# A change to a kernel

A Trainium2 kernel in raw Bass. Each change is traced through the code before it is run; then its result is given, and at the end why.

## The inputs

From the reference program:

~~~python
kernel_name = 'mk_gnn_resnorm_d4_gnn_r16_723f54'
~~~

The reference program's inputs, by name, type and shape:

~~~text
x: float32 [6250, 128]
src: int32 [100000]
dst: int32 [100000]
edge_attr_4: float32 [100000, 4]
edge_attr_8: float32 [100000, 8]
edge_weight: float32 [100000]
L0_gnn_l1_Wl: float32 [128, 128]
L0_gnn_l1_bl: float32 [128]
L0_gnn_l1_Wr: float32 [128, 128]
L0_gnn_l1_br: float32 [128]
L0_gnn_l1_att: float32 [128]
L0_gnn_l1_Wres: float32 [128, 128]
L0_gnn_l1_bias: float32 [128]
L0_gnn_l2_Wl: float32 [128, 128]
L0_gnn_l2_bl: float32 [128]
L0_gnn_l2_Wr: float32 [128, 128]
L0_gnn_l2_br: float32 [128]
L0_gnn_l2_att: float32 [128]
L0_gnn_l2_Wres: float32 [128, 128]
L0_gnn_l2_bias: float32 [128]
L1_gnn_W1: float32 [257, 128]
L1_gnn_b1: float32 [128]
L1_gnn_W2: float32 [128, 128]
L1_gnn_b2: float32 [128]
L1_gnn_U1: float32 [256, 128]
L1_gnn_c1: float32 [128]
L1_gnn_U2: float32 [128, 128]
L1_gnn_c2: float32 [128]
L2_gnn_W1_s: float32 [32, 32]
L2_gnn_W1_v: float32 [32, 32]
L2_gnn_mW0: float32 [8, 64]
L2_gnn_mb0: float32 [64]
L2_gnn_mW1: float32 [64, 64]
L2_gnn_mb1: float32 [64]
L2_gnn_mW2: float32 [64, 128]
L2_gnn_mb2: float32 [128]
L2_gnn_W2_s: float32 [64, 64]
L2_gnn_W2_v: float32 [64, 32]
L2_gnn_Ws_s: float32 [32, 32]
L2_gnn_Ws_v: float32 [32, 32]
L3_gnn_W1_w: float32 [128, 128]
L3_gnn_W1_b: float32 [128]
~~~

## The kernel

This version passes the check below. Parts that the changes do not touch are left out, as marked.

~~~python
from contextlib import ExitStack
import concourse.bass as bass
from concourse import mybir
P = 128
NODES = 6250
EDGES = 100000
D = 128
WINDOWS = -(-NODES // P)
NPAD = WINDOWS * P
GROUP = 4
UNROLL = 8
STEP = GROUP * UNROLL
# ... lines 13 to 37 left out
def run_groups(eng, groups, stages):
    last = max(lag for entry in stages for lag, _ in (entry if isinstance(entry, list) else [entry]))
    def step(place):
        for entry in stages:
            if isinstance(entry, list):
                for j in range(GROUP):
                    for lag, f in entry:
                        if place(lag):
                            f(*place(lag), j)
            elif place(entry[0]):
                entry[1](*place(entry[0]))
# ... lines 49 to 77 left out
    def sb(name, shape, dt=F32):
        return ctx.enter_context(nc.sbuf_tensor(name, shape, dt))
# ... lines 80 to 91 left out
    t.same = {x: sb(f"same_{x}", [P, TABLE]) for x in "AB"}
# ... lines 93 to 125 left out
def prepare_schedule(nc, t, x, src, dst, edge_weight, edge_attr_4, edge_attr_8):
    with nc.cleanup_on_exit(), ExitStack() as ctx:
        def sem(name):
            return nc.alloc_semaphore("ps" + "_" + name)
        def sb(name, shape, dt=F32):
            return ctx.enter_context(nc.sbuf_tensor("ps_" + name, shape, dt))
# ... lines 132 to 149 left out
        tiles = sb("tiles", [P, WINDOWS])
# ... lines 151 to 282 left out
        def sb(name, shape, dt=F32):
            return ctx.enter_context(nc.sbuf_tensor("pt_" + name, shape, dt))
# ... lines 285 to 292 left out
        last = sb("last", [P, BLOCKS, P])
# ... lines 294 to 297 left out
        bank = ctx.enter_context(nc.psum_tensor("pt_bank", [P, 4, 512], F32))
# ... lines 299 to 406 left out
    _, tiles = nc.values_load_multi_w_load_instructions(
        t.last_tile[sched][0:1, b * BATCH:(b + 1) * BATCH], engines=[mybir.EngineType.SP], min_val=0,
        max_val=(TILES_A if sched == "A" else TILES_B) - 1)
# ... lines 410 to 413 left out
def attention_nodes(nc, t, layer, Wl, bl, Wr, br, Wres, bias):
    with nc.cleanup_on_exit(), ExitStack() as ctx:
        def sem(name):
            return nc.alloc_semaphore(f"an{layer}" + "_" + name)
        def sb(name, shape, dt=F32):
            return ctx.enter_context(nc.sbuf_tensor(f"an{layer}_" + name, shape, dt))
# ... lines 420 to 430 left out
        s_w = sem("s_w")
# ... lines 432 to 442 left out
        with nc.Block() as block:
            @block.sync
            def _(sp):
                for i, m in enumerate((Wl, Wr, Wres)):
                    sp.dma_start(W[:, i, :], m).then_inc(s_w, 16)
                for i, v in enumerate((bl, br, bias)):
# ... lines 449 to 522 left out
def attention_sweep(nc, t, layer, att):
    groups = TILES_A // GROUP
    C = D + 1
    E = GROUP * P
    with nc.cleanup_on_exit(), ExitStack() as ctx:
        def sem(name):
            return nc.alloc_semaphore(f"as{layer}" + "_" + name)
        def sb(name, shape, dt=F32):
            return ctx.enter_context(nc.sbuf_tensor(f"as{layer}_" + name, shape, dt))
        def ps(name, shape):
            return ctx.enter_context(nc.psum_tensor(f"as{layer}_" + name, shape, F32))
# ... lines 534 to 536 left out
        dst_row = sb("dst_row", [P, 4, E])
        hot_t = sb("hot_t", [P, 4, GROUP, P])
        masked = sb("masked", [P, 2, GROUP, P])
        leaky = sb("leaky", [P, 2, E])
# ... lines 541 to 550 left out
        z = ps("z", [P, 2, E])
        score = ps("score", [P, 2, GROUP, P])
        turned = ps("turned", [P, 2, GROUP, P])
        total = ps("total", [P, 2, 512])
# ... lines 555 to 576 left out
        with nc.Block() as block:
# ... lines 578 to 581 left out
            def _(sp):
                sp.dma_start(att_col[:, :], att.rearrange("(p o) -> p o", o=1)).then_inc(s_att, 16)
                def stage(g, q, r):
# ... lines 585 to 587 left out
                    sp.dma_start(dst_row[:, q % 4, :], t.dst_rows["A"].rearrange("(g j) e -> g (j e)", j=GROUP)[bass.ds(g, 1)]
                                 .to_broadcast([P, E])).then_inc(s_window[q % 4], 16)
# ... lines 590 to 593 left out
            def _(act):
# ... lines 595 to 601 left out
                def outside_t(g, q, r):
                    wait(act, s_hot, g + 1)
                    wait(act, s_exps, g - 1)
                    act.activation(masked[:, q % 2], hot_t[:, q % 4], ACT.Copy, scale=BIG, bias=-BIG).then_inc(s_outside, 1)
# ... lines 606 to 609 left out
                def exps_g(g, q, r):
# ... lines 611 to 614 left out
                    for j in range(GROUP):
                        last = act.activation(weight_t[:, q % 2, j, :], masked[:, q % 2, j, :], ACT.Exp, bias=minus_max[:, q % 4, j:j + 1])
# ... lines 617 to 723 left out
        last = pe.transpose(bank[:, w // 4, (w % 4) * P:(w % 4 + 1) * P], source[:, w, :], t.ident[:, :])
# ... lines 725 to 728 left out
def max_nodes(nc, t, W1, b1):
    with nc.cleanup_on_exit(), ExitStack() as ctx:
        def sem(name):
            return nc.alloc_semaphore("mn_" + name)
        def sb(name, shape, dt=F32):
            return ctx.enter_context(nc.sbuf_tensor("mn_" + name, shape, dt))
        W = sb("W", [P, 2, P])
        bias = sb("bias", [P, P])
# ... lines 737 to 747 left out
        s_w = sem("s_w")
# ... lines 749 to 760 left out
        with nc.Block() as block:
            @block.sync
            def _(sp):
                sp.dma_start(W[:, :, :], W1[0:2 * D, :].rearrange("(k p) n -> p k n", p=P)).then_inc(s_w, 16)
                sp.dma_start(bias[:, :], row(b1)).then_inc(s_w, 16)
# ... lines 766 to 792 left out
            def _(dve):
                step = Chain(dve, s_dve)
                dve.wait_ge(s_w, 32)
                def products(b):
                    p = b % 2
                    wait(dve, s_out[p], 32 * (b // 2))
                    for w in range(BATCH):
# ... lines 800 to 802 left out
                        dve.tensor_tensor(O[:, p, w, D:], prod[:, n % 4, D:2 * D], bias[:, :], ALU.add).then_inc(s_o, 1)
# ... lines 804 to 840 left out
def max_sweep(nc, t, W1, W2):
    groups = TILES_B // GROUP
    E = GROUP * P
    with nc.cleanup_on_exit(), ExitStack() as ctx:
        def sem(name):
            return nc.alloc_semaphore("ms_" + name)
        def sb(name, shape, dt=F32):
            return ctx.enter_context(nc.sbuf_tensor("ms_" + name, shape, dt))
        def ps(name, shape):
            return ctx.enter_context(nc.psum_tensor("ms_" + name, shape, F32))
# ... lines 851 to 853 left out
        dst_row = sb("dst_row", [P, 4, E])
        seg_row = sb("seg_row", [P, UNROLL, E])
        ew_row = sb("ew_row", [1, 4, E])
        W1c = sb("W1c", [1, D])
        W2_sb = sb("W2", [P, D])
        hot_t = sb("hot_t", [P, 2, GROUP, P])
        hidden_sb = sb("hidden", [P, 2, E])
        running = sb("running", [P, 2, E])
# ... lines 862 to 865 left out
        hidden = ps("hidden_ps", [P, 2, E])
        message = ps("message", [P, 2, E])
        turned = ps("turned", [P, 2, E])
        total = ps("total", [P, 2, GROUP, P])
        s_w = sem("s_w")
# ... lines 871 to 889 left out
        with nc.Block() as block:
# ... lines 891 to 894 left out
            def _(sp):
                sp.dma_start(W1c[:, :], W1[2 * D:2 * D + 1, :]).then_inc(s_w, 16)
                sp.dma_start(W2_sb[:, :], W2).then_inc(s_w, 16)
# ... lines 898 to 905 left out
            def _(act):
# ... lines 907 to 910 left out
                def rows_g(g, q, r):
# ... lines 912 to 915 left out
                    for out, table in ((dst_row[:, k], t.dst_rows["B"]), (seg_row[:, q], t.seg_rows)):
                        act.dma_start(out, table.rearrange("(g j) e -> g (j e)", j=GROUP)[bass.ds(g, 1)]
                                      .to_broadcast([P, E])).then_inc(s_window[k], 16)
# ... lines 919 to 929 left out
            def _(pe):
                pe.wait_ge(s_w, 32)
                def message_g(g, q, r):
                    wait(pe, s_relu, g + 1)
                    wait(pe, s_running, g - 1)
                    pe.matmul(message[:, q % 2, :], W2_sb[:, :], hidden_sb[:, q % 2, :], start=True, stop=True).then_inc(s_message, 1)
# ... lines 936 to 961 left out
            def _(dve):
                dve.memset(running[:, 1, E - 1:E], 0.0)
# ... lines 964 to 973 left out
                def running_g(g, q, r):
# ... lines 975 to 977 left out
                    dve.tensor_tensor_scan(running[:, q % 2, :], seg_row[:, q, :], message[:, q % 2, :],
                                           running[:, (q - 1) % 2, E - 1:E], ALU.add, ALU.max).then_inc(s_running, 1)
# ... lines 980 to 997 left out
def update_nodes(nc, t, b2, U1, c1, U2, c2, W1_s, W1_v, Ws_s, Ws_v):
    inv = 1.0 / 32 ** 0.5
    with nc.cleanup_on_exit(), ExitStack() as ctx:
        def sem(name):
            return nc.alloc_semaphore("un_" + name)
        def sb(name, shape, dt=F32):
            return ctx.enter_context(nc.sbuf_tensor("un_" + name, shape, dt))
# ... lines 1005 to 1024 left out
        s_zero = sem("s_zero")
        s_w = sem("s_w")
# ... lines 1027 to 1048 left out
        with nc.Block() as block:
            @block.gpsimd
            def _(pool):
                pool.memset(WP[:, :, :], 0.0).then_inc(s_zero, 1)
            @block.sync
            def _(sp):
# ... lines 1055 to 1059 left out
                sp.wait_ge(s_zero, 1)
# ... lines 1061 to 1116 left out
                    dve.wait_ge(s_used, b + 1)
                    normalise(dve, step, y[:, p], stats, square[:, :, :], s_var, s_sd, b + 1)
                    dve.engine_nop().then_inc(s_y, 1)
                def products(b):
                    p = b % 2
                    wait(dve, s_out[p], 32 * (b // 2))
                    for w in range(BATCH):
                        n = b * BATCH + w
                        dve.wait_ge(s_prod, n + 1)
                        dve.tensor_copy(O[:, p, w, :], right[:, n % 2, 0:2 * D]).then_inc(s_o, 1)
                run_batches([(0, aggregate), (2, products), (1, residual)])
            @block.scalar
            def _(act):
                def inputs(b):
                    act.wait_ge(s_deg, b + 1)
                    act.activation(deg[:, 1, :], deg[:, 0, :], ACT.Sqrt).then_inc(s_root, 1)
                    act.wait_ge(s_turn, b + 1)
                    copy_batch(act, inT[:, 0], left[:, 0:2])
                    copy_batch(act, inT[:, 1], left[:, 2:4]).then_inc(s_int, 1)
                def hidden(b):
                    act.wait_ge(s_hid, b + 1)
                    act.activation(hidT[:, 0:4, :].rearrange("p w n -> p (w n)"), right[:, 0, :], ACT.Relu, bias=c1_col[:, :])
                    act.activation(hidT[:, 4:7, :].rearrange("p w n -> p (w n)"), right[:, 1, 0:3 * P], ACT.Relu,
                                   bias=c1_col[:, :]).then_inc(s_hidt, 1)
                def root(b):
                    act.wait_ge(s_var, b + 1)
                    act.activation(stats[:, 2, :], stats[:, 1, :], ACT.Sqrt).then_inc(s_sd, 1)
                    act.wait_ge(s_turn2, b + 1)
                    copy_batch(act, yT, left[:, 0:2]).then_inc(s_yt, 1)
                run_batches([(0, inputs), (0, hidden), (1, root)])
            @block.tensor
            def _(pe):
                pe.wait_ge(s_w, 16 * WLOADS)
                pe.wait_ge(s_scaled, 1)
                def turn_in(b):
                    pe.wait_ge(s_agg, b + 1)
                    wait(pe, s_yt, b - 1)
                    turn_batch(pe, t, left[:, 0:2], x1[:, b % 2])
                    turn_batch(pe, t, left[:, 2:4], agg).then_inc(s_turn, 1)
                def products(b):
                    for w in range(BATCH):
                        n = b * BATCH + w
                        wait(pe, s_o, n - 1)
                        if w < 2:
                            wait(pe, s_hidt, b + 2 if b + 2 <= NBATCH else NBATCH)
                        pe.matmul(right[:, n % 2, 0:2 * D], yT[:, w, :], WP[:, :, :].rearrange("p k n -> p (k n)"),
                                  start=True, stop=True).then_inc(s_prod, 1)
                def hidden(b):
                    pe.wait_ge(s_int, b + 1)
                    wait(pe, s_o, (b - 1) * BATCH)
                    for c, n in ((0, 4), (1, 3)):
                        for k in range(2):
                            last = pe.matmul(right[:, c, 0:n * P], U1_sb[:, k, :],
                                             inT[:, k, 4 * c:4 * c + n, :].rearrange("p w n -> p (w n)"), start=(k == 0), stop=(k == 1))
                    last.then_inc(s_hid, 1)
                def turn_out(b):
                    pe.wait_ge(s_y, b + 1)
                    wait(pe, s_int, min(b + 2, NBATCH))
                    turn_batch(pe, t, left[:, 0:2], y[:, b % 2]).then_inc(s_turn2, 1)
                def update(b):
                    pe.wait_ge(s_hidt, b + 1)
                    wait(pe, s_used, b)
                    for w in range(BATCH):
                        last = pe.matmul(right[:, 2 + w // 4, (w % 4) * P:(w % 4 + 1) * P], hidT[:, w, :], U2_sb[:, :], start=True, stop=True)
                    last.then_inc(s_upd, 1)
                def product_inputs_ready(b):
                    pe.wait_ge(s_yt, b + 1)
                run_batches([(0, turn_in), (2, product_inputs_ready), (2, products), (0, hidden), (1, turn_out), (0, update)])
def equi_sweep(nc, t, mW0, mb0, mW1, mb1, mW2, mb2):
    groups = TILES_B // GROUP
    E = GROUP * P
    M = 2 * D
    U = 32
    HID = 64
    with nc.cleanup_on_exit(), ExitStack() as ctx:
        def sem(name):
            return nc.alloc_semaphore("es_" + name)
        def sb(name, shape, dt=F32):
            return ctx.enter_context(nc.sbuf_tensor("es_" + name, shape, dt))
        def ps(name, shape):
# ... lines 1197 to 1210 stand in the diff
        dots = sb("dots", [P, 2, GROUP, 3, U])
        dot = sb("dot", [P, 2, GROUP, U])
        apart = sb("apart", [P, GROUP, P])
        pick = sb("pick", [P, 4, GROUP, P])
# ... lines 1215 to 1221 stand in the diff
        s_w = sem("s_w")
        s_zero = sem("s_zero")
        s_init = sem("s_init")
        s_tick = sem("s_tick")
        s_pace = sem("s_pace")
        s_index = sem("s_index")
        s_gathered = [sem(f"s_gathered{q}") for q in range(UNROLL)]
        s_radial = sem("s_radial")
        s_turned = sem("s_turned")
        s_radial_t = sem("s_radial_t")
        s_h0 = sem("s_h0")
        s_hid0 = sem("s_hid0")
        s_h1 = sem("s_h1")
        s_hid1 = sem("s_hid1")
        s_weights = sem("s_weights")
        s_scaled = sem("s_scaled")
        s_pick = sem("s_pick")
        s_q = sem("s_q")
        s_apart = sem("s_apart")
        s_dots = sem("s_dots")
        s_dot = sem("s_dot")
        s_msg = sem("s_msg")
        s_total = sem("s_total")
        s_acc = sem("s_acc")
        s_stored = [sem(f"s_stored{q}") for q in range(4)]
# ... lines 1247 to 1263 stand in the diff
                    sp.dma_start(t.slab_equi[bass.ds(g * GROUP, GROUP)].rearrange("j p c -> p j c"), acc[:, q % 4]).then_inc(s_stored[q % 4], 16)
                run_groups(sp, groups, [(0, store)])
                for q in range(4):
# ... lines 1267 to 1273 stand in the diff
                    act.activation(radial[:, q % 2], t.ea8[:, bass.ds(g * GROUP, GROUP), :], ACT.Copy).then_inc(s_radial, 1)
                def radial_t_g(g, q, r):
                    wait(act, s_turned, g + 1)
                    wait(act, s_h0, g - 1)
                    act.activation(radial_t[:, q % 2, :], radial_ps[:, q % 2, 0:P], ACT.Copy).then_inc(s_radial_t, 1)
# ... lines 1279 to 1285 stand in the diff
                    act.activation(hid1[0:HID, q % 2, :], h1[:, :], ACT.Silu, bias=b1[:, :]).then_inc(s_hid1, 1)
                def scaled_g(g, q, r):
                    wait(act, s_gathered[q], 16 * GROUP * (r + 1))
                    wait(act, s_msg, g - 3)
                    for j in range(GROUP):
                        last = act.activation(scaled[:, q % 4, j, :], rows[:, q, j, :], ACT.Copy,
                                              scale=t.ea4[:, bass.ds(g * GROUP + j, 1), 0])
                    last.then_inc(s_scaled, 1)
                def pick_g(g, q, r):
                    wait(act, s_total, 2 * (g - 3))
                    wait(act, s_pick, g)
                    for j in range(GROUP):
                        last = act.activation(apart[:, j, :], t.iota_f[:, :], ACT.Square, scale=-1.0,
                                              bias=t.dstrel["B"][:, bass.ds(g * GROUP + j, 1)])
                    last.then_inc(s_apart, 1)
                    wait(act, s_apart, g + 1)
                    act.activation(pick[:, q % 4], apart[:, :, :], ACT.Relu, scale=-1.0, bias=t.ones[:, 0:1]).then_inc(s_pick, 1)
# ... lines 1303 to 1309 stand in the diff
                    wait(pe, s_radial_t, g - 1)
                    pe.transpose(radial_ps[:, q % 2, 0:P], radial[:, q % 2].rearrange("p j k -> p (j k)"), t.ident[:, :]).then_inc(s_turned, 1)
# ... lines 1312 to 1331 stand in the diff
                    wait(pe, s_msg, g + 1)
                    wait(pe, s_acc, GROUP * g - 2)
                    for j in (0, 1):
                        last = pe.matmul(total[:, j, :], pick[:, q % 4, j, :], msg[:, q % 4, j, :], start=True, stop=True)
                    last.then_inc(s_total, 1)
                def total_second(g, q, r):
                    wait(pe, s_acc, GROUP * g)
                    for j in (2, 3):
                        last = pe.matmul(total[:, j, :], pick[:, q % 4, j, :], msg[:, q % 4, j, :], start=True, stop=True)
                    last.then_inc(s_total, 1)
                run_groups(pe, groups, [(6, total_second), (0, turn_g), (1, h0_g), (2, h1_g), (3, weights_g), (5, total_first)])
            @block.vector
            def _(dve):
                dve.memset(hid1[HID:, :, :], 1.0)
                dve.memset(acc[:, 3, GROUP - 1, :], 0.0).then_inc(s_init, 1)
                dve.wait_ge(s_init, 1)
                def part(g, q, i):
                    return w[:, q % 2, :, i * U:(i + 1) * U]
                def msg_g(g, q, r, j):
                    k = q % 2
                    m = q % 4
                    sh = t.ea4[:, bass.ds(g * GROUP, GROUP), 1:4].unsqueeze(3).to_broadcast([P, GROUP, 3, U])
                    vectors = rows[:, q, :, U:].rearrange("p j (d u) -> p j d u", d=3)
                    if j == 0:
                        wait(dve, s_gathered[q], 16 * GROUP * (r + 1))
                        wait(dve, s_weights, g + 1)
                        wait(dve, s_dot, 2 * (g - 1))
                        dve.tensor_tensor(dots[:, k], vectors, sh, ALU.mult).then_inc(s_dots, 1)
                        dve.tensor_tensor(q_s[:, k], part(g, q, 2), rows[:, q, :, 0:U], ALU.mult).then_inc(s_q, 1)
                    elif j == 1:
                        wait(dve, s_dots, g + 1)
                        dve.tensor_tensor(dot[:, k], dots[:, k, :, 0, :], dots[:, k, :, 1, :], ALU.add).then_inc(s_dot, 1)
                        wait(dve, s_scaled, g + 1)
                        wait(dve, s_total, 2 * (g - 3))
                        dve.tensor_tensor(msg[:, m, :, 0:U], part(g, q, 0), scaled[:, m, :, 0:U], ALU.mult)
                    elif j == 2:
                        wait(dve, s_dot, 2 * g + 1)
                        dve.tensor_tensor(dot[:, k], dot[:, k], dots[:, k, :, 2, :], ALU.add).then_inc(s_dot, 1)
                        wait(dve, s_q, g + 1)
                        dve.tensor_tensor(msg[:, m, :, 2 * U:5 * U].rearrange("p j (d u) -> p j d u", d=3),
                                          q_s[:, k].unsqueeze(2).to_broadcast([P, GROUP, 3, U]), sh, ALU.mult)
                    else:
                        wait(dve, s_dot, 2 * g + 2)
                        dve.tensor_tensor(msg[:, m, :, U:2 * U], part(g, q, 1), dot[:, k], ALU.mult)
                        dve.tensor_tensor(msg[:, m, :, 5 * U:].rearrange("p j (d u) -> p j d u", d=3),
                                          part(g, q, 3).unsqueeze(2).to_broadcast([P, GROUP, 3, U]),
                                          scaled[:, m, :, U:].rearrange("p j (d u) -> p j d u", d=3), ALU.mult).then_inc(s_msg, 1)
                def acc_g(g, q, r, j):
                    wait(dve, s_total, 2 * g + 1 + j // 2)
                    wait(dve, s_stored[q % 4], 16 * uses(q, r, 4))
                    before = acc[:, q % 4, j - 1, :] if j else acc[:, (q - 1) % 4, GROUP - 1, :]
                    wait(dve, s_acc, g * GROUP + j)
                    dve.scalar_tensor_tensor(out=acc[:, q % 4, j, :], in0=before, scalar=t.same["B"][:, bass.ds(g * GROUP + j, 1)],
                                             in1=total[:, j, :], op0=ALU.mult, op1=ALU.add).then_inc(s_acc, 1)
                run_groups(dve, groups, [[(6, acc_g), (4, msg_g)]])
def equi_nodes(nc, t, W2_s, W2_v):
    U = 32
    C = D + 1
    SILU_C = 1.6790524
    with nc.cleanup_on_exit(), ExitStack() as ctx:
        def sem(name):
            return nc.alloc_semaphore("en_" + name)
        def sb(name, shape, dt=F32):
            return ctx.enter_context(nc.sbuf_tensor("en_" + name, shape, dt))
        WB = sb("WB", [P, 2, 5 * U])
        acc = sb("acc", [P, 3, BATCH, 2 * D])
        skip = sb("skip", [P, 3, BATCH, D])
        x2 = sb("x2", [P, 3, BATCH, D])
        accT = sb("accT", [P, 2, BATCH, P])
        G = sb("G", [P, BATCH, 5 * U])
        gates = sb("gates", [P, BATCH, 2 * U])
        y = sb("y", [P, 2, BATCH, D])
        square = sb("square", [P, BATCH, D])
        stats = sb("stats", [P, 5, BATCH])
        O = sb("O", [P, 2, BATCH, C])
        turned = ctx.enter_context(nc.psum_tensor("en_turned", [P, 4, 512], F32))
        prod = ctx.enter_context(nc.psum_tensor("en_prod", [P, 4, 512], F32))
        s_zero = sem("s_zero")
        s_w = sem("s_w")
        s_in = [sem(f"s_in{p}") for p in range(3)]
# ... lines 1412 to 1426 left out
        with nc.Block() as block:
            @block.gpsimd
            def _(pool):
                pool.memset(WB[:, :, :], 0.0).then_inc(s_zero, 1)
            @block.sync
            def _(sp):
                sp.wait_ge(s_zero, 1)
# ... lines 1434 to 1490 left out
            def _(act):
# ... lines 1492 to 1496 left out
                def gates_and_root(b):
# ... lines 1498 to 1500 left out
                    act.activation(gates[:, :, :], G[:, :, 0:2 * U], ACT.Silu).then_inc(s_gates, 1)
# ... lines 1502 to 1526 left out
        def sb(name, shape, dt=F32):
            return ctx.enter_context(nc.sbuf_tensor("ns_" + name, shape, dt))
# ... lines 1529 to 1581 left out
def norm_nodes(nc, t, W1_w, W1_b, out):
    C = D + 1
    with nc.cleanup_on_exit(), ExitStack() as ctx:
        def sem(name):
            return nc.alloc_semaphore("nn_" + name)
        def sb(name, shape, dt=F32):
            return ctx.enter_context(nc.sbuf_tensor("nn_" + name, shape, dt))
        W = sb("W", [P, P])
        WT = sb("WT", [P, P])
        bias = sb("bias", [P, D])
# ... lines 1592 to 1602 left out
        s_w = sem("s_w")
# ... lines 1604 to 1619 left out
        with nc.Block() as block:
            @block.sync
            def _(sp):
                sp.dma_start(W[:, :], W1_w).then_inc(s_w, 16)
                sp.dma_start(bias[:, :], row(W1_b)).then_inc(s_w, 16)
# ... lines 1625 to 1646 left out
            def _(pool):
                pool.wait_ge(s_w, 32)
                for b in range(NBATCH):
                    pool.wait_ge(s_in[b % 3], 16 * (BATCH + 1) * (b // 3 + 1))
                    wait(pool, s_used, b - 1)
                    pool.tensor_tensor(r[:, b % 2], x3[:, b % 3], bcast_mid(bias[:, :], BATCH), ALU.add).then_inc(s_biased, 1)
# ... lines 1653 to 1707 left out
def graph_layers(nc, a, out):
    with ExitStack() as ctx:
# ... lines 1710 to 1715 left out
        for i in range(2):
            attention_nodes(nc, t, i, *layer(f"L0_gnn_l{i + 1}", "Wl bl Wr br Wres bias"))
            attention_sweep(nc, t, i, a[f"L0_gnn_l{i + 1}_att"])
        max_nodes(nc, t, *layer("L1_gnn", "W1 b1"))
        max_sweep(nc, t, *layer("L1_gnn", "W1 W2"))
        update_nodes(nc, t, *layer("L1_gnn", "b2 U1 c1 U2 c2"), *layer("L2_gnn", "W1_s W1_v Ws_s Ws_v"))
        equi_sweep(nc, t, *layer("L2_gnn", "mW0 mb0 mW1 mb1 mW2 mb2"))
# ... lines 1723 to 1751 left out
~~~

## The check

Each version is built for the chip and then run in the instruction-level simulator with its race detector on. The run must end, and the outputs must be finite and agree with the reference within bounds. A version can fail by a data race, a semaphore race, a deadlock, NaN or inf, wrong values, a read of memory that it has not written, or a refusal by the build. The simulator fills memory that was never written with NaN and refuses most reads of bytes that still belong to an earlier tile.

## Change 1, to the kernel above

~~~diff
--- before.py
+++ after.py
@@ -1197,14 +1197,14 @@
             return ctx.enter_context(nc.psum_tensor("es_" + name, shape, F32))
         slots = sb("slots", [P, UNROLL, GROUP], I32)
         rows = sb("rows", [P, UNROLL, GROUP, D])
-        W0 = sb("W0", [GROUP * 8, GROUP, HID])
-        W1_sb = sb("W1", [HID, HID])
+        W0 = sb("W0", [GROUP * 8, 2, 2, HID])
+        W1_sb = sb("W1", [2 * HID, 2, HID])
         W2_sb = sb("W2", [HID + 1, D])
-        b0 = sb("b0", [HID, 1])
+        b0 = sb("b0", [2 * HID, 1])
         b1 = sb("b1", [HID, 1])
         radial = sb("radial", [P, 2, GROUP, 8])
         radial_t = sb("radial_t", [GROUP * 8, 2, P])
-        hid0 = sb("hid0", [HID, 2, E])
+        hid0 = sb("hid0", [2 * HID, 2, E // 2])
         hid1 = sb("hid1", [HID + 1, 2, E])
         scaled = sb("scaled", [P, 4, GROUP, D])
         q_s = sb("q_s", [P, 2, GROUP, U])
@@ -1215,7 +1215,7 @@
         msg = sb("msg", [P, 4, GROUP, M])
         acc = sb("acc", [P, 4, GROUP, M])
         radial_ps = ps("radial_ps", [GROUP * 8, 2, 512])
-        h0 = ps("h0", [HID, 512])
+        h0 = ps("h0", [P, 512])
         h1 = ps("h1", [HID, 512])
         w = ps("w", [P, 2, GROUP, D])
         total = ps("total", [P, GROUP, M])
@@ -1247,17 +1247,19 @@
         with nc.Block() as block:
             @block.gpsimd
             def _(pool):
-                pool.memset(W0[:, :, :], 0.0).then_inc(s_zero, 1)
+                pool.memset(W0[:, :, :, :], 0.0).then_inc(s_zero, 1)
+                pool.memset(W1_sb[:, :, :], 0.0).then_inc(s_zero, 1)
                 gather_rows(pool, t, "B", groups, t.sv, D, slots, rows, s_msg, 1, s_index, s_gathered, s_tick)
             @block.sync
             def _(sp):
-                sp.wait_ge(s_zero, 1)
+                sp.wait_ge(s_zero, 2)
                 for j in range(GROUP):
-                    sp.dma_start(W0[8 * j:8 * j + 8, j, :], mW0).then_inc(s_w, 16)
-                sp.dma_start(W1_sb[:, :], mW1).then_inc(s_w, 16)
+                    sp.dma_start(W0[8 * j:8 * j + 8, j // 2, j % 2, :], mW0).then_inc(s_w, 16)
+                for i in range(2):
+                    sp.dma_start(W1_sb[i * HID:(i + 1) * HID, i, :], mW1).then_inc(s_w, 16)
+                    sp.dma_start(b0[i * HID:(i + 1) * HID, :], mb0.rearrange("(p o) -> p o", o=1)).then_inc(s_w, 16)
                 sp.dma_start(W2_sb[0:HID, :], mW2).then_inc(s_w, 16)
                 sp.dma_start(W2_sb[HID:, :], mb2.rearrange("(o n) -> o n", o=1)).then_inc(s_w, 16)
-                sp.dma_start(b0[:, :], mb0.rearrange("(p o) -> p o", o=1)).then_inc(s_w, 16)
                 sp.dma_start(b1[:, :], mb1.rearrange("(p o) -> p o", o=1)).then_inc(s_w, 16)
                 def store(g, q, r):
                     wait(sp, s_acc, GROUP * (g + 1))
@@ -1267,7 +1269,7 @@
                     sp.wait_ge(s_stored[q], 16 * groups // 4)
             @block.scalar
             def _(act):
-                act.wait_ge(s_w, 16 * 9)
+                act.wait_ge(s_w, 16 * 11)
                 act.wait_ge(s_init, 1)
                 def radial_g(g, q, r):
                     wait(act, s_turned, g - 1)
@@ -1279,7 +1281,7 @@
                 def hid0_g(g, q, r):
                     wait(act, s_h0, g + 1)
                     wait(act, s_h1, g - 1)
-                    act.activation(hid0[:, q % 2, :], h0[:, :], ACT.Silu, bias=b0[:, :]).then_inc(s_hid0, 1)
+                    act.activation(hid0[:, q % 2, :], h0[:, 0:2 * P], ACT.Silu, bias=b0[:, :]).then_inc(s_hid0, 1)
                 def hid1_g(g, q, r):
                     wait(act, s_h1, g + 1)
                     wait(act, s_weights, g - 1)
@@ -1303,7 +1305,7 @@
                 run_groups(act, groups, [(0, radial_g), (2, hid0_g), (1, radial_t_g), (3, hid1_g), (3, scaled_g), (4, pick_g)])
             @block.tensor
             def _(pe):
-                pe.wait_ge(s_w, 16 * 9)
+                pe.wait_ge(s_w, 16 * 11)
                 pe.wait_ge(s_init, 1)
                 def turn_g(g, q, r):
                     wait(pe, s_radial, g + 1)
@@ -1312,20 +1314,24 @@
                 def h0_g(g, q, r):
                     wait(pe, s_radial_t, g + 1)
                     wait(pe, s_hid0, g)
-                    for j in range(GROUP):
-                        last = pe.matmul(h0[:, j * P:(j + 1) * P], W0[:, j, :], radial_t[:, q % 2, :], start=True, stop=True)
+                    for c in range(2):
+                        last = pe.matmul(h0[:, c * P:(c + 1) * P], W0[:, c, :, :].rearrange("k i n -> k (i n)"), radial_t[:, q % 2, :], start=True, stop=True)
                     last.then_inc(s_h0, 1)
                 def h1_g(g, q, r):
                     wait(pe, s_hid0, g + 1)
                     wait(pe, s_hid1, g)
                     pe.sem_inc(s_pace, 1)
-                    pe.matmul(h1[:, :], W1_sb[:, :], hid0[:, q % 2, :], start=True, stop=True).then_inc(s_h1, 1)
+                    for i in range(2):
+                        last = pe.matmul(h1[:, i * 2 * P:(i + 1) * 2 * P], W1_sb[:, i, :],
+                                         hid0[:, q % 2, :], start=True, stop=True)
+                    last.then_inc(s_h1, 1)
                 def weights_g(g, q, r):
                     wait(pe, s_hid1, g + 1)
                     wait(pe, s_msg, g - 1)
                     pe.sem_inc(s_pace, 1)
                     for j in range(GROUP):
-                        last = pe.matmul(w[:, q % 2, j, :], hid1[:, q % 2, j * P:(j + 1) * P], W2_sb[:, :], start=True, stop=True)
+                        place = (2 * (j % 2) + j // 2) * P
+                        last = pe.matmul(w[:, q % 2, j, :], hid1[:, q % 2, place:place + P], W2_sb[:, :], start=True, stop=True)
                     last.then_inc(s_weights, 1)
                 def total_first(g, q, r):
                     wait(pe, s_pick, g + 1)
~~~

### Trace

1. The hunks, in order.
   - Tiles: `W0` becomes [32, 2, 2, 64], `W1_sb` [128, 2, 64], `b0` [128, 1], and `hid0` [128, 2, 256].
   - PSUM: `h0` grows from [64, 512] to [128, 512].
   - Pool: the `W0` memset gets a fourth index. A second memset of `W1_sb` also increments `s_zero`.
   - SP: waits for `s_zero` 2. The `W0` loads are re-indexed, `W1_sb` and `b0` are each loaded twice, and the single `b0` load goes.
   - ACT: the `s_w` threshold becomes `16 * 11`, and `hid0_g` reads `h0[:, 0:2 * P]`.
   - PE: the threshold becomes `16 * 11`. `h0_g` issues two matmuls instead of four, `h1_g` two instead of one, and `weights_g` reads column `place` of `hid1`.

2. Space. In PSUM, per partition: `radial_ps` is 2*512*4 = 4096 B, `h0` 2048, `h1` 2048, `w` 2*4*128*4 = 4096, `total` 4*256*4 = 4096. The sum is 16384 B, exactly the eight banks. `h0` gained partitions, not bytes per partition, so the sum is unchanged. In SBUF, `W0` stays at 1024 B, `W1_sb` goes from 256 to 512 and `hid0` from 4096 to 2048. The net is a fall.

3. `s_zero`. The only printed increments are the two Pool memsets, one each, and the only printed wait is `sp.wait_ge(s_zero, 2)`. The value 2 needs both, whichever core or memset ends first. `gather_rows(...)` is passed `s_msg`, `s_index`, `s_gathered` and `s_tick`, not `s_zero`, so its own Pool work cannot meet this wait. The two memsets write different tensors, so the Trainium skill's warning that consecutive Pool instructions are not a barrier between Q7 cores has nothing to act on.

4. The weight loads.
   - For j = 0, 1, 2, 3, `W0[8 * j:8 * j + 8, j // 2, j % 2, :]` gives rows 0-7 at (0,0), 8-15 at (0,1), 16-23 at (1,0) and 24-31 at (1,1). Each is [8, 64], the size of the old `W0[8j:8j+8, j, :]`.
   - `W1_sb` gets `mW1` in rows 0-63 of plane 0 and rows 64-127 of plane 1. Rows 64-127 of plane 0 and 0-63 of plane 1 keep the memset zero.
   - `b0` gets `mb0` in partitions 0-63 and again in 64-127.

   Could a load land before the memset it must follow? Every load is issued on SP after the `s_zero` wait, and the destinations of the loads are disjoint.

5. `s_w`. The loads count 4 for `W0`, 2 for `W1_sb`, 2 for `b0`, 2 for `W2_sb` and 1 for `b1`: 11, so 176 = `16 * 11`. The old list was 4 + 1 + 2 + 1 + 1 = 9, matching the old constant. A shared semaphore for several DMAs is dangerous at a partial count, but 176 is the sum of all the increments, so reaching it means that all landed. Both readers, ACT (for `b0` and `b1`) and PE (for the weights), were raised. The memset zeros are also covered for PE: Pool to `s_zero`, to the SP wait, to the loads, to `s_w`.

6. `h0_g`, values. For c = 0, the stationary operand is `W0[:, 0, :, :]` flattened to [32, 128], and the moving operand is `radial_t[:, q % 2, :]`, [32, 128]. Output partition i*64 + n holds hidden unit n of tile j = 2c + i, because only rows 8j to 8j+7 of that 64-column half are non-zero. So columns 0-127 hold tiles 0 (low half) and 1 (high half), and columns 128-255 hold tiles 2 and 3. The inner dims (i, n) are contiguous, 64 and 1 step, so the flattening is one run. Columns number 128 on the stationary side and 128 on the moving side; the output is within one bank.

7. Does the second `start=True` in bank `h0` spoil the first result? The Trainium skill's PSUM page says that `first_mm` clears the written-bits, not the data, over the bank. Nothing accumulates onto the first block later, so columns 0-127 keep their values. The bank's columns 256-511 are now never written in this phase; is anything reading them? `hid0_g` reads `h0[:, 0:2 * P]`, that is 0-255 only. That slice would have been the hazard, and it closes it.

8. `hid0_g`. The shape is [128, 256] in and out, `E // 2` = 256 = `2 * P`, with a bias of [128, 1] matching all partitions. All 128 partitions of both slots are written before any reader: trip 0 writes slot 0, trip 1 slot 1. That matters because `h1_g` multiplies the other half by zero, and a NaN there would survive the zero. Those halves hold finite Silu results, so the zero blocks add exactly 0.

9. `h1_g`. For i = 0, `W1_sb[:, 0, :]` [128, 64] picks partitions 0-63 and writes `h1[:, 0:256]`: tiles 0 then 2. For i = 1, it writes `h1[:, 256:512]`: tiles 1 then 3. So `h1` is filled over all 512 columns, and `hid1_g` copying `h1[:, :]` into [64, 512] reads no stale column. K = 128 is the full array, and both operands start at partition 0.

10. `weights_g`. `place` for j = 0..3 is (0+0)*128 = 0, (2+0)*128 = 256, (0+1)*128 = 128, (2+1)*128 = 384. Against step 9, the column order is tile 0 at 0, tile 2 at 128, tile 1 at 256, tile 3 at 384. Each j takes its own block, and the last slice ends at 512. `w[:, q % 2, j, :]` is therefore in the old order, so `msg_g`'s `part(...)` needs no change. The ones row `hid1[HID:]` is constant along columns, so the permutation does not touch the bias.

11. Ordering across slots. The increment in `h1_g` sits on the last matmul only. The Trainium skill's TensorE page states that MATMULs complete in program order, so `s_h1` covers both.
    - Group 0: `hid0_g` writes slot 0, `s_hid0` = 1, and `h1_g` waits for 1.
    - Group 2: `hid0_g` waits `s_h1` for 1, so group 0's two reads of slot 0 are over before the overwrite.
    - A middle group, say 100: `h0_g` waits `s_hid0` for 100, so group 99's read of `h0` has ended; `h1_g` waits `s_hid1` for 100, so group 99's read of `h1` has ended before either of its two matmuls.
    - The last group, G-1, raises `s_h0`, `s_hid0` and `s_h1` to G: still one per group, so no total moved.

    PE and ACT therefore do not meet in one of these banks. `s_pace` keeps one `sem_inc` in each of the two stages.

12. Other users of the changed tiles. The printed stages of Pool, SP and DVE name none of `h0`, `hid0`, `b0` or `W1_sb` beyond the lines above, and `gather_rows` is not handed them. Its body is left out, but its arguments do not involve the change.

13. Weighing. The packing, the tile order, the load count and the waits agree. The riskiest new access is PE's read of all 128 rows of `W1_sb` against `hid0`, where the unused half must be zero and finite: `pool.memset(W1_sb[:, :, :], 0.0)` with `sp.wait_ge(s_zero, 2)` closes the first, and the full-partition `hid0_g` the second. The permutation is closed by `place = (2 * (j % 2) + j // 2) * P`. The forecast is that the version passes.

Verdict before the run: it passes the check (chance of passing: 95 in 100).

### Result

The version passed the check.

## Why change 1 passed

A near version failed with a data race:

~~~text
PsumBankConflict: PSUM bank conflict (core 0): PE WRITE(es_h1) and the earlier PE WRITE(es_h1) both use PSUM bank 3, partitions 0-31, and nothing orders them: the earlier instruction is PE instruction #12061 and engine PE is only synchronized with PE instructions through #12057. PSUM collision: two Tensor Engine matmuls from different row tiles (stationary operands at SBUF partitions 0 and 64, tiling mode 64x64) write the same PSUM bank quadrant (partitions 0-63 and 0-63) without ordering. The PE array runs different row tiles of one tiling mode concurrently; on trn2 this is NRT error 1004 (PSUM_COLLISION) at 4 or more fp32 columns per matmul and silently wrong sums at 1-2 columns.
[cut]
~~~

From that version to this one:

~~~diff
--- before.py
+++ after.py
@@ -1199,5 +1199,5 @@
         rows = sb("rows", [P, UNROLL, GROUP, D])
         W0 = sb("W0", [GROUP * 8, 2, 2, HID])
-        W1_sb = sb("W1", [2 * HID, HID])
+        W1_sb = sb("W1", [2 * HID, 2, HID])
         W2_sb = sb("W2", [HID + 1, D])
         b0 = sb("b0", [2 * HID, 1])
@@ -1249,12 +1249,13 @@
             def _(pool):
                 pool.memset(W0[:, :, :, :], 0.0).then_inc(s_zero, 1)
+                pool.memset(W1_sb[:, :, :], 0.0).then_inc(s_zero, 1)
                 gather_rows(pool, t, "B", groups, t.sv, D, slots, rows, s_msg, 1, s_index, s_gathered, s_tick)
             @block.sync
             def _(sp):
-                sp.wait_ge(s_zero, 1)
+                sp.wait_ge(s_zero, 2)
                 for j in range(GROUP):
                     sp.dma_start(W0[8 * j:8 * j + 8, j // 2, j % 2, :], mW0).then_inc(s_w, 16)
                 for i in range(2):
-                    sp.dma_start(W1_sb[i * HID:(i + 1) * HID, :], mW1).then_inc(s_w, 16)
+                    sp.dma_start(W1_sb[i * HID:(i + 1) * HID, i, :], mW1).then_inc(s_w, 16)
                     sp.dma_start(b0[i * HID:(i + 1) * HID, :], mb0.rearrange("(p o) -> p o", o=1)).then_inc(s_w, 16)
                 sp.dma_start(W2_sb[0:HID, :], mW2).then_inc(s_w, 16)
@@ -1322,6 +1323,6 @@
                     pe.sem_inc(s_pace, 1)
                     for i in range(2):
-                        last = pe.matmul(h1[:, i * 2 * P:(i + 1) * 2 * P], W1_sb[i * HID:(i + 1) * HID, :],
-                                         hid0[i * HID:(i + 1) * HID, q % 2, :], start=True, stop=True)
+                        last = pe.matmul(h1[:, i * 2 * P:(i + 1) * 2 * P], W1_sb[:, i, :],
+                                         hid0[:, q % 2, :], start=True, stop=True)
                     last.then_inc(s_h1, 1)
                 def weights_g(g, q, r):
~~~

The easiest place to break is `h1_g`: two matmuls write different columns of one PSUM bank, `h1`, on the same partitions 0-63.

The near version gave them `W1_sb[i * HID:(i + 1) * HID, :]` and `hid0[i * HID:(i + 1) * HID, q % 2, :]`, so the contraction rows started at partition 0 and then at 64. The message names that: stationary operands at SBUF partitions 0 and 64, tiling mode 64x64, both writing `es_h1` in bank 3. Disjoint columns do not help. The rule comes from the message and from the Trainium skill's PSUM page: different row tiles of one tiling mode may not write one bank and quadrant unless something orders them.

This version reads `W1_sb[:, i, :]` and `hid0[:, q % 2, :]`, 128 rows from partition 0 in both matmuls, so there is only one row tile. The other half must then contribute nothing. `pool.memset(W1_sb[:, :, :], 0.0)`, ordered before the loads by `sp.wait_ge(s_zero, 2)`, makes those weight rows zero, and the full-partition write in `hid0_g` keeps what they multiply defined.

On a chip. No chip run of this version is shown, and a pass in the simulator leaves that open.

The trace in hindsight. The forecast was right. Step 9 carries the deciding fact, "K = 128 is the full array, and both operands start at partition 0", but uses it only for shape and legality. The trace never asks whether the two writes into `h1` could come from different row tiles, and step 13 ranks the zero half as the riskiest access instead. Step 11 cites in-order completion of MATMULs without the PSUM page's row-tile rule on sharing a bank, which does not apply to operands that share one row tile.

The result bears out the count of 11 loads, the tile permutation and the zero blocks. Step 12 leaned on the arguments of `gather_rows`, whose body is left out.

To carry over. When a matmul is split along the contraction rows into several that write one PSUM bank, check each stationary operand's start partition and row count: different row tiles of one tiling mode on the same bank and quadrant, with nothing that orders them, collide even at disjoint columns.
